# A change to a kernel

A Trainium2 kernel in Tile. Each change is traced through the code before it is run; then its result is given, and at the end why.

## The inputs

From the reference program:

~~~python
kernel_name = 'mk_flamingo_gated_d1_seqx_r8_b656b7'
~~~

The reference program's inputs, by name, type and shape:

~~~text
x: float32 [32, 100, 256]
ctx_2048: float32 [32, 1444, 256]
g_xattn: float32 [1]
g_ffn: float32 [1]
L0_xattn_Wq: float32 [256, 256]
L0_xattn_bq: float32 [256]
L0_xattn_Wk: float32 [256, 256]
L0_xattn_bk: float32 [256]
L0_xattn_Wv: float32 [256, 256]
L0_xattn_bv: float32 [256]
L0_xattn_Wo: float32 [256, 256]
L0_xattn_bo: float32 [256]
L0_ffn_Wr: float32 [256, 12]
L0_ffn_br: float32 [12]
L0_ffn_w1: float32 [12, 256, 640]
L0_ffn_b1: float32 [12, 640]
L0_ffn_w2: float32 [12, 640, 256]
L0_ffn_b2: float32 [12, 256]
L0_ffn_Wp1: float32 [256, 128]
L0_ffn_bp1: float32 [128]
L0_ffn_Wp2: float32 [128, 1]
L0_ffn_bp2: float32 [1]
~~~

## The kernel

This version passes the check below. Parts that the changes do not touch are left out, as marked.

~~~python
from contextlib import ExitStack
import concourse.bass as bass
import concourse.tile as tile
from concourse import mybir
from concourse.masks import make_identity
from concourse._compat import with_exitstack
F32 = mybir.dt.float32
I32 = mybir.dt.int32
BF16 = mybir.dt.bfloat16
AF = mybir.ActivationFunctionType
ALU = mybir.AluOpType
AX = mybir.AxisListType
PSUM = bass.MemoryType.PSUM
DATA = mybir.DependencyInfo(mybir.DependencyClass.Sync, mybir.DependencyReason.DATA)
P = 128
B, S, D, T = 32, 100, 256, 1444
NH, HD = 16, 16
E, K_TOP, DF = 12, 3, 640
EPS = 1e-5
NT = B * S
SCALE = 1.0 / HD**0.5
PIECES = [(0, 482), (482, 482), (964, 480)]
CHUNKS = [(P * i, P) for i in range(10)] + [(1280, 82), (1362, 82)]
NCH = len(CHUNKS)
VW = HD + 1
ROW = D + 1
WROW = 2 * DF + DF // P * D + DF // P + D
GROUPS = [4] * 7 + [3, 1]
FILL = 1024
FIRST_PUT = 8
NBIG, NSMALL = 37, 12
def row_bc(src, n):
    return src.rearrange("(o n) -> o n", o=1).to_broadcast([P, n])
def rsqrt_eps(nc, pool, neghalf, var, rows, n, name):
    ve = pool.tile([P, n], F32, tag="ve", name=f"ve_{name}")
    nc.vector.tensor_scalar_add(ve[:rows], var, EPS)
    rs = pool.tile([P, n], F32, tag="rstd", name=f"rstd_{name}")
    nc.gpsimd.tensor_tensor(rs[:rows], ve[:rows], neghalf[:rows, :n], ALU.pow)
    return rs
class Router:
    def __init__(self, ctx, tc, a, neghalf, ident):
        self.tc, self.nc = tc, tc.nc
        self.neghalf, self.ident = neghalf, ident
        nc = self.nc
        const = ctx.enter_context(tc.tile_pool(name="rconst", bufs=1))
        dram = ctx.enter_context(tc.tile_pool(name="rdram", bufs=1, space=bass.MemoryType.DRAM))
        self.xs = dram.tile([E * NT + 2 * P, ROW], F32, tag="xs", name="xs")
        self.acc = dram.tile([NT + 2 * P, D], F32, tag="acc", name="acc")
        self.x2 = dram.tile([B, S, D], F32, tag="x2", name="x2")
        def tile_of(name, shape, dtype=F32):
            return const.tile(shape, dtype, tag=name, name=name)
        self.wr = tile_of("wr", [P, 2, E])
        nc.sync.dma_start(self.wr, a["Wr"].rearrange("(k p) e -> p k e", p=P))
        self.br = tile_of("br", [P, E])
        nc.sync.dma_start(self.br, row_bc(a["br"], E))
        self.ones = tile_of("ones", [P, P])
        nc.gpsimd.memset(self.ones, 1.0)
        self.tri = tile_of("tri", [P, P])
        nc.gpsimd.memset(self.tri, 1.0)
        nc.gpsimd.affine_select(
            out=self.tri,
            in_=self.tri,
# ... lines 63 to 69 left out
        self.expert = tile_of("expert", [P, E])
        nc.gpsimd.iota(as_int[:, :E], pattern=[[1, E]], base=0, channel_multiplier=0)
        nc.gpsimd.tensor_copy(self.expert, as_int[:, :E])
        self.region = tile_of("region", [P, E])
        nc.gpsimd.tensor_scalar_mul(self.region, self.expert, float(NT))
        number = tile_of("number", [P, B], I32)
        nc.gpsimd.iota(number, pattern=[[S, B]], base=0, channel_multiplier=1)
        self.token = tile_of("token", [P, B])
        nc.gpsimd.tensor_copy(self.token, number)
        self.zero = tile_of("zero", [P, FILL])
        nc.gpsimd.memset(self.zero, 0.0)
        self.none = none = tile_of("none", [P, 2, ROW])
        nc.gpsimd.memset(none, 0.0)
        spare = tile_of("spare", [P, 2], I32)
        nc.gpsimd.iota(spare, pattern=[[P, 2]], base=NT, channel_multiplier=1)
        nc.gpsimd.tensor_copy(none[:, :, D], spare)
        self.total = tile_of("total", [S, 2, E])
        nc.vector.memset(self.total, 0.0)
        self.st = {}
        self.puts = []
        self.group_of = {}
        at = 0
        for g, n in enumerate(GROUPS):
            for i in range(n):
                self.group_of[at + i] = (g, i)
            at += n
    def start(self, ctx, bank):
        self.rows = ctx.enter_context(self.tc.tile_pool(name="rrows", bufs=FIRST_PUT + 6))
        self.sm = ctx.enter_context(self.tc.tile_pool(name="rsm", bufs=2))
        self.slots = ctx.enter_context(self.tc.tile_pool(name="rslots", bufs=4))
        self.bank = bank
    def clear(self, b, i):
        nc = self.nc
        n = b * NCH + i
        flat = self.xs.rearrange("r c -> (r c)").rearrange("(p f) -> p f", p=P)
        at, end = n * FILL, (E * NT + 2 * P) * ROW // P
        if at < end:
            w = min(FILL, end - at)
            nc.sync.dma_start(flat[:, at : at + w], self.zero[:, :w])
            if at + w == end:
                nc.sync.dma_start(
                    self.xs[E * NT :, :].rearrange("(h p) c -> p h c", p=P), self.none
                )
        if n < (NT + 2 * P) // P:
            nc.sync.dma_start(self.acc[n * P : (n + 1) * P, :], self.zero[:, :D])
    def norm(self, b, xt):
        nc, sm = self.nc, self.sm
        bst = sm.tile([S, 6], F32, tag="rbst", name=f"rbst_{b}")
        nc.vector.bn_stats(bst, xt)
        mv = sm.tile([S, 2], F32, tag="rmv", name=f"rmv_{b}")
        nc.vector.bn_aggr(mv, bst)
        rstd = rsqrt_eps(nc, sm, self.neghalf, mv[:, 1:2], S, 1, f"r{b}")
        xr = self.rows.tile([S, ROW], F32, tag="xr", name=f"xr_{b}")
        nc.vector.tensor_scalar(
            xr[:, :D], xt, mv[:, 0:1], rstd[:S], op0=ALU.subtract, op1=ALU.mult
        )
        nc.gpsimd.tensor_copy(xr[:, D:ROW], self.token[:S, b : b + 1])
        self.st["xr", b] = xr
    def logits(self, b, pl):
        nc = self.nc
        g, i = self.group_of[b]
        if i == 0:
            self.st["lg", g] = self.sm.tile([S, 4, E], F32, tag="lg", name=f"lg_{g}")
        xT = self.st.pop(("xT", b))
        for k in range(2):
            nc.tensor.matmul(
                pl[:S, :E],
                xT[:, k * S : (k + 1) * S],
                self.wr[:, k, :],
                start=(k == 0),
                stop=(k == 1),
            )
        nc.vector.tensor_tensor(self.st["lg", g][:, i, :], pl[:S, :E], self.br[:S], ALU.add)
    def last_of_group(self, b):
        g, i = self.group_of[b]
        return i == GROUPS[g] - 1
    def choose(self, b):
        nc, sm = self.nc, self.sm
        g, _ = self.group_of[b]
        n = GROUPS[g]
        lg = self.st.pop(("lg", g))[:, :n]
        def new(name, shape, dtype=F32):
            t = sm.tile([S, 4] + shape, dtype, tag=name, name=f"{name}_{g}")
            return t[:, :n]
        red = new("red", [1])
        nc.vector.tensor_reduce(red, lg, axis=AX.X, op=ALU.max)
        prob = new("prob", [E])
        nc.vector.tensor_tensor(prob, lg, red.to_broadcast([S, n, E]), ALU.subtract)
        nc.scalar.activation(prob, prob, AF.Exp)
        tot = new("tot", [1])
        nc.vector.tensor_reduce(tot, prob, axis=AX.X, op=ALU.add)
        nc.vector.reciprocal(tot, tot)
        nc.vector.tensor_tensor(prob, prob, tot.to_broadcast([S, n, E]), ALU.mult)
        top = new("top", [8])
        idx = new("idx", [8], mybir.dt.uint32)
        for i in range(n):
            nc.vector.max(out=top[:, i, :], in_=prob[:, i, :])
            nc.vector.max_index(idx[:, i, :], top[:, i, :], prob[:, i, :])
        idf = new("idf", [K_TOP])
        nc.vector.tensor_copy(idf, idx[:, :, :K_TOP])
        hot = new("hot", [K_TOP, E])
        nc.vector.tensor_tensor(
            hot,
            self.expert[:S].unsqueeze(1).unsqueeze(1).to_broadcast([S, n, K_TOP, E]),
            idf.unsqueeze(3).to_broadcast([S, n, K_TOP, E]),
            ALU.is_equal,
        )
        sel = new("sel", [E])
        nc.vector.tensor_reduce(
            sel, hot.rearrange("p n k e -> p n e k"), axis=AX.X, op=ALU.add
        )
        before = new("before", [E])
        total = self.total
        for i in range(n):
            nc.vector.tensor_copy(before[:, i, :], total[:, 0, :])
            nc.vector.tensor_tensor(total[:, 0, :], total[:, 0, :], sel[:, i, :], ALU.add)
        ew = new("ew", [K_TOP])
        nc.vector.tensor_tensor(
            ew, top[:, :, :K_TOP], top[:, :, 0:1].to_broadcast([S, n, K_TOP]), ALU.subtract
        )
        nc.scalar.activation(ew, ew, AF.Exp)
        nc.vector.tensor_reduce(tot, ew, axis=AX.X, op=ALU.add)
        nc.vector.reciprocal(tot, tot)
        nc.vector.tensor_tensor(ew, ew, tot.to_broadcast([S, n, K_TOP]), ALU.mult)
        hw = new("hw", [K_TOP, E])
        nc.vector.tensor_tensor(
            hw, hot, ew.unsqueeze(3).to_broadcast([S, n, K_TOP, E]), ALU.mult
        )
        part = sm.tile([S, E], F32, tag="part", name=f"part_{g}")
        nc.vector.tensor_reduce(
            part, hw.rearrange("p n k e -> p e (n k)"), axis=AX.X, op=ALU.add
        )
        nc.vector.tensor_tensor(total[:, 1, :], total[:, 1, :], part, ALU.add)
        self.st["chosen", g] = hot, sel, before
    def place(self, b):
        nc, sm = self.nc, self.sm
        g, _ = self.group_of[b]
        n = GROUPS[g]
        hot, sel, before = self.st.pop(("chosen", g))
        pr = self.bank(f"rpr_{g}")
        nc.tensor.matmul(
            pr[:S, : n * E],
            self.tri[:S, :S],
            sel.rearrange("p n e -> p (n e)"),
            start=True,
            stop=False,
        )
        nc.tensor.matmul(
            pr[:S, : n * E],
            self.ones[:S, :S],
            before.rearrange("p n e -> p (n e)"),
            start=False,
            stop=True,
        )
        row = sm.tile([S, 4, E], F32, tag="row", name=f"row_{g}")[:, :n]
        nc.vector.tensor_tensor(
            row,
            pr[:S, : n * E].rearrange("p (n e) -> p n e", e=E),
            self.region[:S].unsqueeze(1).to_broadcast([S, n, E]),
            ALU.add,
        )
        nc.vector.tensor_tensor(
            hot, hot, row.unsqueeze(2).to_broadcast([S, n, K_TOP, E]), ALU.mult
        )
        slot = sm.tile([S, 4, K_TOP], F32, tag="slot", name=f"slot_{g}")[:, :n]
        nc.vector.tensor_reduce(slot, hot, axis=AX.X, op=ALU.add)
        sl = self.slots.tile([S, 4, K_TOP], I32, tag="sl", name=f"sl_{g}")[:, :n]
        nc.vector.tensor_copy(sl, slot)
        self.st["sl", g] = sl
    def put(self, b):
        nc = self.nc
        g, _ = self.group_of[b]
        sl = self.st.pop(("sl", g))
        n = GROUPS[g]
        for i in range(n):
            xr = self.st.pop(("xr", b - n + 1 + i))
            for k in range(K_TOP):
                put = nc.gpsimd.indirect_dma_start(
                    out=self.xs,
                    out_offset=bass.IndirectOffsetOnAxis(ap=sl[:, i, k : k + 1], axis=0),
                    in_=xr,
                    in_offset=None,
                )
                self.tc.add_to_no_dep_group("puts", put.ins)
                self.tc.declare_no_dep(put.ins, group="puts", reason="rows of their own")
                self.puts.append(put.ins)
def mixture(ctx, tc, a, r, gates, out):
    nc = tc.nc
    NI = DF // P
    NBLK = NBIG + NSMALL
    ff = ctx.enter_context(tc.tile_pool(name="ff", bufs=1))
    wexp = ctx.enter_context(tc.tile_pool(name="wexp", bufs=4))
    work = ctx.enter_context(tc.tile_pool(name="work", bufs=3))
    def tile_of(name, shape, dtype=F32):
        return ff.tile(shape, dtype, tag=name, name=name)
# ... lines 265 to 280 left out
    ps_m = ctx.enter_context(tc.tile_pool(name="ps_m", bufs=1, space=PSUM))
    ps_t = ctx.enter_context(tc.tile_pool(name="ps_xt", bufs=2, space=PSUM))
    ps_h = ctx.enter_context(tc.tile_pool(name="ps_h", bufs=3, space=PSUM))
    ps_o = ctx.enter_context(tc.tile_pool(name="ps_o", bufs=2, space=PSUM))
    pc = ps_m.tile([P, 512], F32, tag="m", name="pcount")
# ... lines 286 to 294 left out
    def vec(name, dtype=F32):
        return tile_of(name, [P, E], dtype)
# ... lines 297 to 306 left out
    def prefix(dst, src):
        nc.vector.tensor_tensor_scan(dst, one, src, 0.0, op0=ALU.mult, op1=ALU.add)
# ... lines 309 to 325 left out
    scale_of = tile_of("scale_of", [P, NBLK])
    def table(at, n, lo, hi, skip, size, name):
        def wide(t):
            return t.unsqueeze(1).to_broadcast([P, n, E])
        idx = block[:, :n].unsqueeze(2).to_broadcast([P, n, E])
        own = tile_of(f"own_{name}", [P, n, E])
# ... lines 332 to 335 left out
        def pick(dst):
            nc.vector.tensor_tensor(got, got, own, ALU.mult)
            nc.vector.tensor_reduce(dst[:, at : at + n], got, axis=AX.X, op=ALU.add)
        nc.vector.tensor_tensor(got, own, wide(r.expert), ALU.mult)
        nc.vector.tensor_reduce(expert_of[:, at : at + n], got, axis=AX.X, op=ALU.add)
        first = vec(f"first_{name}")
# ... lines 342 to 361 left out
    x_row = tile_of("x_row", [P, 2, NBLK], I32)
    def rows_of(at, n):
        s = slice(at, at + n)
        nc.vector.tensor_scalar(
# ... lines 366 to 384 left out
    def halves(i):
        return 2 if i < NBIG else 1
    def gather(i):
        w = wexp.tile([P, WROW], F32, tag="w", name=f"w_{i}")
# ... lines 389 to 394 left out
        xg = work.tile([P, 2, ROW], F32, tag="xg", name=f"xg_{i}")
        for h in range(halves(i)):
# ... lines 397 to 402 left out
            if i == 0:
                for put in r.puts:
                    tc.add_manual_dep(get.ins, put.name, DATA, reason="routed rows")
        return w, xg
    def turn(i, xg):
        n = halves(i)
        pt = ps_t.tile([P, 2, 2, P], F32, tag="pt", name=f"xpt_{i}")
        for h in range(n):
            for k in range(2):
                nc.tensor.transpose(pt[:, k, h, :], xg[:, h, k * P : (k + 1) * P], r.ident)
        xT = work.tile([P, 2, 2, P], F32, tag="xT", name=f"xT_{i}")
        nc.vector.tensor_copy(xT[:, :, :n, :], pt[:, :, :n, :])
        return xT
    def layer1(i, w, xT):
        n = halves(i)
        hT = work.tile([P, NI, 2 * P], F32, tag="hT", name=f"hT_{i}")
        for j in range(NI):
            ph = ps_h.tile([P, 512], F32, tag="ph", name=f"ph_{i}_{j}")
# ... lines 421 to 432 left out
    def layer2(i, w, hT):
        n = halves(i)
        po = ps_o.tile([P, 2, D], F32, tag="po", name=f"po_{i}")
# ... lines 436 to 445 left out
    def target(i, xg):
        n = halves(i)
        to = work.tile([P, 2], I32, tag="to", name=f"to_{i}")
        nc.vector.tensor_copy(to[:, :n], xg[:, :n, D])
        return to
    behind_sent = []
    def add_up(i, w, po, to):
        n = halves(i)
        b2 = work.tile([P, D], F32, tag="b2", name=f"b2_{i}")
        nc.gpsimd.tensor_scalar_mul(b2, w[:, B2 : B2 + D], scale_of[:, i : i + 1])
        y = work.tile([P, 2, D], F32, tag="y", name=f"y_{i}")
# ... lines 457 to 465 left out
        for h in range(n):
# ... lines 467 to 475 left out
            for other in behind_sent:
                tc.add_manual_dep(send.ins, other.name, DATA, reason="sums")
            sent.append(send.ins)
        behind_sent[:] = sent
    AHEAD = 2
    got = {i: gather(i) for i in range(AHEAD)}
    xTs = {0: turn(0, got[0][1])}
    behind = None
    for i in range(NBLK):
        w, xg = got.pop(i)
        to = target(i, xg)
# ... lines 487 to 493 left out
        behind = i, w, layer2(i, w, hT), to
# ... lines 495 to 499 left out
    for q in range(0, B, 4):
        load = nc.sync.dma_start(acc[:, q : q + 4, :], rows[:, q : q + 4, :])
        for other in behind_sent:
            tc.add_manual_dep(load.ins, other.name, DATA, reason="sums")
# ... lines 504 to 506 left out
    pp = ps_m.tile([P, 512], F32, tag="m", name="pp")
# ... lines 508 to 517 left out
    pt = ps_m.tile([P, 512], F32, tag="m", name="ppt")
# ... lines 519 to 524 left out
    ph = ps_m.tile([P, 512], F32, tag="m", name="pgate")
# ... lines 526 to 537 left out
    pz = ps_m.tile([P, 512], F32, tag="m", name="pz")
    nc.tensor.matmul(pz[:S, :B], wide2, hid, start=True, stop=True)
    fac = tile_of("fac", [S, B])
    nc.scalar.activation(fac, pz[:S, :B], AF.Sigmoid, bias=bp2[:S])
    nc.vector.tensor_scalar(fac, fac, 0.7, -0.8, op0=ALU.is_gt, op1=ALU.mult)
    nc.vector.tensor_scalar(fac, fac, 1.0, gates[:S, 1:2], op0=ALU.add, op1=ALU.mult)
    out_t = out.rearrange("b s d -> s b d")
    for q in range(0, B, 4):
        for b in range(q, q + 4):
            nc.vector.scalar_tensor_tensor(
# ... lines 548 to 551 left out
                op0=ALU.mult,
                op1=ALU.add,
            )
        nc.sync.dma_start(out_t[:, q : q + 4, :], x2[:, q : q + 4, :])
@with_exitstack
def flamingo_block(ctx: ExitStack, tc: tile.TileContext, a: dict, out: bass.AP):
    nc = tc.nc
    const = ctx.enter_context(tc.tile_pool(name="const", bufs=1))
    def load_const(name, shape, src, pool=const):
        t = pool.tile(shape, F32, tag=name, name=name)
        nc.sync.dma_start(t, src)
        return t
    ident = const.tile([P, P], F32, tag="ident", name="ident")
    make_identity(nc, ident)
    neghalf = const.tile([P, 1], F32, tag="neghalf", name="neghalf")
    nc.gpsimd.memset(neghalf, -0.5)
    wq = load_const("wq", [P, 2, D], a["wq"].rearrange("(k p) f -> p k f", p=P))
    wk = load_const("wk", [P, 2, D], a["wk"].rearrange("(k p) f -> p k f", p=P))
    wv = load_const("wv", [P, 2, D], a["wv"].rearrange("(k p) f -> p k f", p=P))
    bq = load_const("bq", [P, 4], a["bq"])
    bk = load_const("bk", [P, 2], a["bk"])
    bv = load_const("bv", [P, 4], a["bv"])
    bo = load_const("bo", [P, D], row_bc(a["bo"], D))
    wo = load_const("wo", [P, 4, D], a["wo"])
    gates = const.tile([P, 2], F32, tag="gates", name="gates")
    nc.sync.dma_start(gates[:, 0:1], row_bc(a["g_xattn"], 1))
    nc.sync.dma_start(gates[:, 1:2], row_bc(a["g_ffn"], 1))
    nc.scalar.activation(gates, gates, AF.Tanh)
    bqs = const.tile([P, 4], F32, tag="bqs", name="bqs")
    nc.vector.tensor_scalar_mul(bqs, bq, SCALE)
    own = load_const("own", [P, 2], a["own"])
    nc.vector.tensor_scalar_mul(own, own, SCALE)
    router = Router(ctx, tc, a, neghalf, ident)
    with ExitStack() as att:
        ctxp = att.enter_context(tc.tile_pool(name="ctxp", bufs=2))
        ktp = att.enter_context(tc.tile_pool(name="ktp", bufs=3))
        etp = att.enter_context(tc.tile_pool(name="etp", bufs=3))
        qp = att.enter_context(tc.tile_pool(name="qp", bufs=3))
        sm = att.enter_context(tc.tile_pool(name="sm", bufs=2))
        xp = att.enter_context(tc.tile_pool(name="xp", bufs=4))
        fixed = att.enter_context(tc.tile_pool(name="fixed", bufs=1))
        ps_r = att.enter_context(tc.tile_pool(name="ps_r", bufs=3, space=PSUM))
        ps_av = att.enter_context(tc.tile_pool(name="ps_av", bufs=1, space=PSUM))
        ps_m = att.enter_context(tc.tile_pool(name="ps_m", bufs=1, space=PSUM))
        st: dict = {}
        def bank(name):
            return ps_m.tile([P, 512], F32, tag="m", name=name)
        def pair(name):
            return [
                ps_r.tile([P, 2, 512], F32, tag="r", name=f"{name}_{i}") for i in range(2)
            ]
        vs = [fixed.tile([P, NCH, NH, VW], F32, tag=f"v{i}", name=f"v{i}") for i in range(2)]
        for v in vs:
            nc.gpsimd.memset(v[:, :, :, HD:VW], 1.0)
        mts = [
            fixed.tile([S, 4, 4, 32], F32, tag=f"mt{i}", name=f"mt{i}") for i in range(2)
        ]
        for mt in mts:
            nc.gpsimd.memset(mt, 0.0)
        ones3 = fixed.tile([P, P], BF16, tag="ones3", name="ones3")
        nc.gpsimd.memset(ones3, 1.0)
        spread = fixed.tile([P, P], F32, tag="spread", name="spread")
        for r in range(4):
            at = 32 * r + HD
            nc.vector.tensor_copy(
                spread[:, 32 * r : 32 * r + 32], ident[:, at : at + 1].to_broadcast([P, 32])
            )
        av = ps_av.tile([P, 4, S], F32, tag="av", name="av")
        nc.vector.memset(av, 0.0)
        bvb = fixed.tile([P, 4, S], F32, tag="bvb", name="bvb")
        nc.vector.tensor_copy(bvb, bv.unsqueeze(2).to_broadcast([P, 4, S]))
        pb = bank("pbo")
        for s in range(4):
            nc.tensor.matmul(
                pb[:S, :D], bvb[:, s, :], wo[:, s, :], start=(s == 0), stop=(s == 3)
            )
        gbo = fixed.tile([S, D], F32, tag="gbo", name="gbo")
        nc.vector.tensor_tensor(gbo, pb[:S, :D], bo[:S], ALU.add)
        nc.vector.tensor_scalar_mul(gbo, gbo, gates[:S, 0:1])
        def load_batch(b):
            ct = ctxp.tile([P, 2, T], F32, tag="ct", name=f"ct_{b}")
            for k in range(2):
                nc.sync.dma_start(ct[:, k, :], a["ctxT"][b, k * P : (k + 1) * P, :])
            xt = xp.tile([S, D], F32, tag="xt", name=f"xt_{b}")
            nc.sync.dma_start(xt, a["x"][b])
            st["ct", b], st["x", b] = ct, xt
        def q_norm(b):
            xt = st["x", b]
            bst = sm.tile([S, 6], F32, tag="bst", name=f"bst_{b}")
            nc.vector.bn_stats(bst, xt)
            mv = sm.tile([S, 2], F32, tag="mv", name=f"mv_{b}")
            nc.vector.bn_aggr(mv, bst)
            rstd = rsqrt_eps(nc, sm, neghalf, mv[:, 1:2], S, 1, f"a{b}")
            xn = sm.tile([S, D], F32, tag="xn", name=f"xn_{b}")
            nc.vector.tensor_scalar(
                xn, xt, mv[:, 0:1], rstd[:S], op0=ALU.subtract, op1=ALU.mult
            )
            st["xn", b] = xn
        def turns(bq, bx):
            rows = [st.pop(("xn", bq)) if bq is not None else None]
            rows.append(router.st["xr", bx] if bx is not None else None)
            pt = bank(f"pxn_{bq}_{bx}")
            for n, t in enumerate(rows):
                for k in range(2) if t is not None else ():
                    at = (2 * n + k) * S
                    nc.tensor.transpose(
                        pt[:, at : at + S], t[:, k * P : (k + 1) * P], ident[:S, :S]
                    )
            xnT = sm.tile([P, 4 * S], F32, tag="xnT", name=f"xnT_{bq}_{bx}")
            lo, hi = 0 if bq is not None else 2 * S, 4 * S if bx is not None else 2 * S
            nc.scalar.copy(xnT[:, lo:hi], pt[:, lo:hi])
            if bq is not None:
                st["xnT", bq] = xnT[:, : 2 * S]
            if bx is not None:
                router.st["xT", bx] = xnT[:, 2 * S :]
        def projections(bq, bx):
            pq = bank(f"pq_{bq}_{bx}")
            if bq is not None:
                xnT = st.pop(("xnT", bq))
                for gg in range(2):
                    for k in range(2):
                        nc.tensor.matmul(
                            pq[:, gg * S : (gg + 1) * S],
                            wq[:, k, gg * P : (gg + 1) * P],
                            xnT[:, k * S : (k + 1) * S],
                            start=(k == 0),
                            stop=(k == 1),
                        )
            if bx is not None:
                router.logits(bx, pq[:, 2 * S :])
            if bq is None:
                return
            qT = qp.tile([P, 4, S], F32, tag="qT", name=f"qT_{bq}")
            for p in range(2):
                nc.vector.scalar_tensor_tensor(
                    qT[:, p::2, :],
                    pq[:, : 2 * S].rearrange("p (g t) -> p g t", g=2),
                    own[:, p : p + 1],
                    bqs[:, p::2].unsqueeze(2).to_broadcast([P, 2, S]),
                    op0=ALU.mult,
                    op1=ALU.add,
                )
            st["q", bq] = qT
        def k_proj(b, i):
            if i == 0:
                st["k", b] = ktp.tile([P, 2, T], F32, tag="kT", name=f"kT_{b}")
            kT = st["k", b]
            gg, j = divmod(i, 3)
            p0, w = PIECES[j]
            pk = bank(f"pk_{b}_{i}")
            for k in range(2):
                nc.tensor.matmul(
                    pk[:, :w],
                    wk[:, k, gg * P : (gg + 1) * P],
                    st["ct", b][:, k, p0 : p0 + w],
                    start=(k == 0),
                    stop=(k == 1),
                )
            nc.scalar.activation(
                kT[:, gg, p0 : p0 + w], pk[:, :w], AF.Identity, bias=bk[:, gg : gg + 1]
            )
        def v_proj(b, i):
            v = vs[b % 2]
            pv = bank(f"pv_{b}_{i}")
            for n in range(2):
                t0, tn = CHUNKS[2 * i + n]
                for k in range(2):
                    nc.tensor.matmul(
                        pv[:tn, n * D : (n + 1) * D],
                        st["ct", b][:, k, t0 : t0 + tn],
                        wv[:, k, :],
                        start=(k == 0),
                        stop=(k == 1),
                    )
            tn = CHUNKS[2 * i][1]
            nc.scalar.copy(
                v[:tn, 2 * i : 2 * i + 2, :, :HD],
                pv[:tn].rearrange("p (n h d) -> p n h d", n=2, d=HD),
            )
        def scores(b, i):
            if i == 0:
                st["mx", b] = sm.tile([S, 4, 4, 3], F32, tag="mx", name=f"mx_{b}")
            s, j = divmod(i, 3)
            p0, w = PIECES[j]
            tiles = pair(f"ps_{b}_{i}")
            for r in range(4):
                rows = slice(32 * r, 32 * r + 32)
                nc.tensor.matmul(
                    tiles[r // 2][:S, r % 2, :w],
                    st["q", b][rows, s, :],
                    st["k", b][rows, s // 2, p0 : p0 + w],
                    start=True,
                    stop=True,
                )
            for n in range(2):
                nc.vector.tensor_reduce(
                    st["mx", b][:, s, 2 * n : 2 * n + 2, j],
                    tiles[n][:S, :, :w],
                    axis=AX.X,
                    op=ALU.max,
                )
        def maxima(b):
            mt = mts[b % 2]
            negm = sm.tile([S, 4, 4], F32, tag="negm", name=f"negm_{b}")
            nc.vector.tensor_reduce(
                negm, st.pop(("mx", b)), axis=AX.X, op=ALU.max, negate=True
            )
            for i in range(2):
                part = sm.tile([S, 4, 4], BF16, tag=f"part{i}", name=f"part{i}_{b}")
                nc.vector.tensor_copy(part, negm)
                nc.vector.tensor_copy(mt[:, :, :, i], part)
                rest = mt[:, :, :, 2] if i else negm
                nc.vector.tensor_tensor(rest, negm, part, ALU.subtract)
        def maxima_turn(b):
            pm = bank(f"pm_{b}")
            for s in range(4):
                nc.tensor.transpose(
                    pm[:, s * S : (s + 1) * S],
                    mts[b % 2][:, s].rearrange("p r j -> p (r j)"),
                    ident[:S, :S],
                )
            mrow = sm.tile([P, 4 * S], BF16, tag="mrow", name=f"mrow_{b}")
            nc.vector.tensor_copy(mrow, pm[:, : 4 * S])
            st["m", b] = mrow
        def weights(b, c):
# ... lines 777 to 799 left out
            eT = etp.tile([P, 4, 4 * S], F32, tag="eT", name=f"eT_{b}_{c}")
            for n in range(2):
                nc.scalar.activation(
                    eT[:tn, 2 * n : 2 * n + 2, :], tiles[n][:tn, :, : 4 * S], AF.Exp
                )
            st["e", b, c] = eT
        def attend(b, c):
            tn = CHUNKS[c][1]
            eT = st.pop(("e", b, c))
            for s in range(4):
                for r in range(4):
                    h = 8 * (s // 2) + 2 * r + s % 2
                    nc.tensor.matmul(
                        av[32 * r : 32 * r + VW, s, :],
                        vs[b % 2][:tn, c, h, :],
                        eT[:tn, r, s * S : (s + 1) * S],
                        start=(c == 0 and s == 0),
                        stop=(c == NCH - 1),
                        skip_group_check=True,
                    )
        def take(b):
            avs = sm.tile([P, 4 * S], F32, tag="avs", name=f"avs_{b}")
            nc.scalar.copy(avs, av.rearrange("p s t -> p (s t)"))
            st["avs", b] = avs
            xb = sm.tile([S, D], F32, tag="xb", name=f"xb_{b}")
            nc.gpsimd.tensor_tensor(xb, st.pop(("x", b)), gbo, ALU.add)
            st["xb", b] = xb
        def divide(b):
            avs = st.pop(("avs", b))
            pr = bank(f"pr_{b}")
            nc.tensor.matmul(pr[:, : 4 * S], spread, avs, start=True, stop=True)
            rT = sm.tile([P, 4 * S], F32, tag="rT", name=f"rT_{b}")
            nc.scalar.copy(rT, pr[:, : 4 * S])
            nc.vector.reciprocal(rT, rT)
            cT = sm.tile([P, 4, S], F32, tag="cT", name=f"cT_{b}")
            nc.vector.tensor_tensor(cT.rearrange("p s t -> p (s t)"), avs, rT, ALU.mult)
            st["c", b] = cT
        def project(b):
            cT = st.pop(("c", b))
            po = bank(f"po_{b}")
            for s in range(4):
                nc.tensor.matmul(
                    po[:S, :D], cT[:, s, :], wo[:, s, :], start=(s == 0), stop=(s == 3)
                )
            xo = residual(b)
            nc.vector.scalar_tensor_tensor(
                xo, po[:S, :D], gates[:S, 0:1], st.pop(("xb", b)), op0=ALU.mult, op1=ALU.add
            )
            return xo
        router.start(att, bank)
        def residual(b):
            return xp.tile([S, D], F32, tag="xo", name=f"xo_{b}")
        def behind(b, i):
            if b < 0:
                return
            if i == 1:
                divide(b)
            if i == 2:
                xo = project(b)
                nc.sync.dma_start(router.x2[b], xo)
                router.norm(b, xo)
            if i == 7 and router.last_of_group(b):
                router.choose(b)
            if i == 9 and router.last_of_group(b):
                router.place(b)
                if b >= FIRST_PUT:
                    router.put(b)
            if b == FIRST_PUT and i == 9:
                for at in range(b):
                    if router.last_of_group(at):
                        router.put(at)
        LEAD = 2
        load_batch(0)
        q_norm(0)
        turns(0, None)
        projections(0, None)
        load_batch(1)
        for i in range(6):
            k_proj(0, i)
            v_proj(0, i)
        for i in range(NCH):
            scores(0, i)
        q_norm(1)
        turns(1, None)
        projections(1, None)
        for i in range(6):
            k_proj(1, i)
        maxima(0)
        for i in range(LEAD):
            scores(1, i)
        maxima_turn(0)
        for b in range(B):
            for i in range(NCH):
                sb, si = divmod(NCH * (b + 1) + i + LEAD, NCH)
                if sb < B:
                    scores(sb, si)
                if i < 6:
                    if b + 1 < B:
                        v_proj(b + 1, i)
                elif b + 2 < B:
                    k_proj(b + 2, i - 6)
                weights(b, i)
                if i > 0:
                    attend(b, i - 1)
                elif b > 0:
                    attend(b - 1, NCH - 1)
                    take(b - 1)
                nq = b + 2 if b + 2 < B else None
                nx = b - 1 if b > 0 else None
                if i == 5 and (nq, nx) != (None, None):
                    turns(nq, nx)
                if i == 7 and (nq, nx) != (None, None):
                    projections(nq, nx)
                behind(b - 1, i)
                router.clear(b, i)
                if b + 2 < B:
                    if i == 0:
                        load_batch(b + 2)
                    if i == 3:
                        q_norm(b + 2)
                if b + 1 < B:
                    if i == NCH - LEAD:
                        maxima(b + 1)
                    if i == NCH - 1:
                        maxima_turn(b + 1)
        attend(B - 1, NCH - 1)
        take(B - 1)
        for i in range(NCH):
            if i == 5:
                turns(None, B - 1)
            if i == 7:
                projections(None, B - 1)
            behind(B - 1, i)
    mixture(ctx, tc, a, router, gates, out)
def kernel(**inputs):
    import numpy as np
    import concourse.bacc as bacc
    from concourse.bass_utils import run_bass_kernel_spmd
    f = {k: np.asarray(v) for k, v in inputs.items()}
    xa, fn = "L0_xattn_", "L0_ffn_"
    def by_rows(w):
        w = w.reshape((2, 4, 2, HD) + w.shape[1:])
        w = np.moveaxis(w, [1, 3, 0, 2], [0, 1, 2, 3])
        w = np.pad(w, [(0, 0), (0, 32 - HD)] + [(0, 0)] * (w.ndim - 2))
        return w.reshape((P, 4) + w.shape[4:])
    def by_slots(w):
        w = w.reshape(w.shape[:-1] + (2, 4, 2, HD))
        out = np.zeros(w.shape[:-4] + (2, 2) + w.shape[-3:], w.dtype)
        for p in range(2):
            out[..., :, p, :, p, :] = w[..., :, :, p, :]
        return out.reshape(w.shape[:-4] + (4 * P,))
    def blocks(w):
        return w.reshape(E, -1, P, w.shape[2]).transpose(0, 2, 1, 3).reshape(E, P, -1)
    experts = np.concatenate(
        [
            blocks(f[fn + "w1"]),
            blocks(f[fn + "w2"]),
            f[fn + "b1"].reshape(E, -1, P).transpose(0, 2, 1),
            np.broadcast_to(f[fn + "b2"][:, None, :], (E, P, D)),
        ],
        axis=2,
# ... lines 961 to 985 left out
    for name, v in arrays.items():
        v = np.ascontiguousarray(v)
        feed[f"in_{name}"] = v
        aps[name] = nc.dram_tensor(
            f"in_{name}", v.shape, mybir.dt.from_np(v.dtype), kind="ExternalInput"
        ).ap()
    out = nc.dram_tensor("out_x", (B, S, D), F32, kind="ExternalOutput").ap()
# ... lines 993 to 997 left out
~~~

## The check

Each version is built for the chip and then run in the instruction-level simulator with its race detector on. The run must end, and the outputs must be finite and agree with the reference within bounds. A version can fail by a data race, a semaphore race, a deadlock, NaN or inf, wrong values, a read of memory that it has not written, or a refusal by the build. The simulator fills memory that was never written with NaN and refuses most reads of bytes that still belong to an earlier tile. Tile gives a tile its slot at its first write; tiles of one tag take their slots in the order in which the code first writes them, while other ready work may be reordered; a deadlock over slots is found when the kernel is built.

## Change 1, to the kernel above

~~~diff
--- before.py
+++ after.py
@@ -49,10 +49,9 @@
         self.x2 = dram.tile([B, S, D], F32, tag="x2", name="x2")
         def tile_of(name, shape, dtype=F32):
             return const.tile(shape, dtype, tag=name, name=name)
+        self.a = a
         self.wr = tile_of("wr", [P, 2, E])
-        nc.sync.dma_start(self.wr, a["Wr"].rearrange("(k p) e -> p k e", p=P))
         self.br = tile_of("br", [P, E])
-        nc.sync.dma_start(self.br, row_bc(a["br"], E))
         self.ones = tile_of("ones", [P, P])
         nc.gpsimd.memset(self.ones, 1.0)
         self.tri = tile_of("tri", [P, P])
@@ -93,6 +92,10 @@
             for i in range(n):
                 self.group_of[at + i] = (g, i)
             at += n
+    def load(self):
+        nc, a = self.nc, self.a
+        nc.sync.dma_start(self.wr, a["Wr"].rearrange("(k p) e -> p k e", p=P))
+        nc.sync.dma_start(self.br, row_bc(a["br"], E))
     def start(self, ctx, bank):
         self.rows = ctx.enter_context(self.tc.tile_pool(name="rrows", bufs=FIRST_PUT + 6))
         self.sm = ctx.enter_context(self.tc.tile_pool(name="rsm", bufs=2))
@@ -120,10 +123,11 @@
         nc.vector.bn_aggr(mv, bst)
         rstd = rsqrt_eps(nc, sm, self.neghalf, mv[:, 1:2], S, 1, f"r{b}")
         xr = self.rows.tile([S, ROW], F32, tag="xr", name=f"xr_{b}")
+        nc.gpsimd.tensor_copy(xr[:, D:ROW], self.token[:S, b : b + 1])
+        yield
         nc.vector.tensor_scalar(
             xr[:, :D], xt, mv[:, 0:1], rstd[:S], op0=ALU.subtract, op1=ALU.mult
         )
-        nc.gpsimd.tensor_copy(xr[:, D:ROW], self.token[:S, b : b + 1])
         self.st["xr", b] = xr
     def logits(self, b, pl):
         nc = self.nc
@@ -156,6 +160,7 @@
         prob = new("prob", [E])
         nc.vector.tensor_tensor(prob, lg, red.to_broadcast([S, n, E]), ALU.subtract)
         nc.scalar.activation(prob, prob, AF.Exp)
+        yield
         tot = new("tot", [1])
         nc.vector.tensor_reduce(tot, prob, axis=AX.X, op=ALU.add)
         nc.vector.reciprocal(tot, tot)
@@ -178,16 +183,17 @@
         nc.vector.tensor_reduce(
             sel, hot.rearrange("p n k e -> p n e k"), axis=AX.X, op=ALU.add
         )
+        ew = new("ew", [K_TOP])
+        nc.vector.tensor_tensor(
+            ew, top[:, :, :K_TOP], top[:, :, 0:1].to_broadcast([S, n, K_TOP]), ALU.subtract
+        )
+        nc.scalar.activation(ew, ew, AF.Exp)
+        yield
         before = new("before", [E])
         total = self.total
         for i in range(n):
             nc.vector.tensor_copy(before[:, i, :], total[:, 0, :])
             nc.vector.tensor_tensor(total[:, 0, :], total[:, 0, :], sel[:, i, :], ALU.add)
-        ew = new("ew", [K_TOP])
-        nc.vector.tensor_tensor(
-            ew, top[:, :, :K_TOP], top[:, :, 0:1].to_broadcast([S, n, K_TOP]), ALU.subtract
-        )
-        nc.scalar.activation(ew, ew, AF.Exp)
         nc.vector.tensor_reduce(tot, ew, axis=AX.X, op=ALU.add)
         nc.vector.reciprocal(tot, tot)
         nc.vector.tensor_tensor(ew, ew, tot.to_broadcast([S, n, K_TOP]), ALU.mult)
@@ -565,24 +571,30 @@
     make_identity(nc, ident)
     neghalf = const.tile([P, 1], F32, tag="neghalf", name="neghalf")
     nc.gpsimd.memset(neghalf, -0.5)
-    wq = load_const("wq", [P, 2, D], a["wq"].rearrange("(k p) f -> p k f", p=P))
-    wk = load_const("wk", [P, 2, D], a["wk"].rearrange("(k p) f -> p k f", p=P))
-    wv = load_const("wv", [P, 2, D], a["wv"].rearrange("(k p) f -> p k f", p=P))
-    bq = load_const("bq", [P, 4], a["bq"])
-    bk = load_const("bk", [P, 2], a["bk"])
-    bv = load_const("bv", [P, 4], a["bv"])
-    bo = load_const("bo", [P, D], row_bc(a["bo"], D))
-    wo = load_const("wo", [P, 4, D], a["wo"])
-    gates = const.tile([P, 2], F32, tag="gates", name="gates")
-    nc.sync.dma_start(gates[:, 0:1], row_bc(a["g_xattn"], 1))
-    nc.sync.dma_start(gates[:, 1:2], row_bc(a["g_ffn"], 1))
-    nc.scalar.activation(gates, gates, AF.Tanh)
-    bqs = const.tile([P, 4], F32, tag="bqs", name="bqs")
-    nc.vector.tensor_scalar_mul(bqs, bq, SCALE)
-    own = load_const("own", [P, 2], a["own"])
-    nc.vector.tensor_scalar_mul(own, own, SCALE)
+    def tile_of(name, shape):
+        return const.tile(shape, F32, tag=name, name=name)
+    wk, wq, wv = (tile_of(n, [P, 2, D]) for n in ("wk", "wq", "wv"))
+    bq, own, bk = tile_of("bq", [P, 4]), tile_of("own", [P, 2]), tile_of("bk", [P, 2])
+    bqs = tile_of("bqs", [P, 4])
+    bv, bo, wo = tile_of("bv", [P, 4]), tile_of("bo", [P, D]), tile_of("wo", [P, 4, D])
+    gates = tile_of("gates", [P, 2])
+    def first_loads():
+        nc.sync.dma_start(wk, a["wk"].rearrange("(k p) f -> p k f", p=P))
+        nc.scalar.dma_start(wq, a["wq"].rearrange("(k p) f -> p k f", p=P))
+        nc.scalar.dma_start(bk, a["bk"])
+        nc.scalar.dma_start(bq, a["bq"])
+        nc.scalar.dma_start(own, a["own"])
+        nc.scalar.dma_start(wv, a["wv"].rearrange("(k p) f -> p k f", p=P))
+    def later_loads():
+        nc.sync.dma_start(bv, a["bv"])
+        nc.sync.dma_start(wo, a["wo"])
+        nc.sync.dma_start(bo, row_bc(a["bo"], D))
+        nc.sync.dma_start(gates[:, 0:1], row_bc(a["g_xattn"], 1))
+        nc.sync.dma_start(gates[:, 1:2], row_bc(a["g_ffn"], 1))
     router = Router(ctx, tc, a, neghalf, ident)
-    with ExitStack() as att:
+    E_T = mybir.EngineType
+    ordered = {E_T.PE, E_T.DVE, E_T.Activation, E_T.SP}
+    with ExitStack() as att, tc.manual_schedule(engines=ordered):
         ctxp = att.enter_context(tc.tile_pool(name="ctxp", bufs=2))
         ktp = att.enter_context(tc.tile_pool(name="ktp", bufs=3))
         etp = att.enter_context(tc.tile_pool(name="etp", bufs=3))
@@ -611,29 +623,41 @@
         ones3 = fixed.tile([P, P], BF16, tag="ones3", name="ones3")
         nc.gpsimd.memset(ones3, 1.0)
         spread = fixed.tile([P, P], F32, tag="spread", name="spread")
-        for r in range(4):
-            at = 32 * r + HD
-            nc.vector.tensor_copy(
-                spread[:, 32 * r : 32 * r + 32], ident[:, at : at + 1].to_broadcast([P, 32])
-            )
         av = ps_av.tile([P, 4, S], F32, tag="av", name="av")
-        nc.vector.memset(av, 0.0)
-        bvb = fixed.tile([P, 4, S], F32, tag="bvb", name="bvb")
-        nc.vector.tensor_copy(bvb, bv.unsqueeze(2).to_broadcast([P, 4, S]))
-        pb = bank("pbo")
-        for s in range(4):
-            nc.tensor.matmul(
-                pb[:S, :D], bvb[:, s, :], wo[:, s, :], start=(s == 0), stop=(s == 3)
-            )
         gbo = fixed.tile([S, D], F32, tag="gbo", name="gbo")
-        nc.vector.tensor_tensor(gbo, pb[:S, :D], bo[:S], ALU.add)
-        nc.vector.tensor_scalar_mul(gbo, gbo, gates[:S, 0:1])
+        def constants():
+            for r in range(4):
+                at = 32 * r + HD
+                nc.vector.tensor_copy(
+                    spread[:, 32 * r : 32 * r + 32], ident[:, at : at + 1].to_broadcast([P, 32])
+                )
+            nc.vector.memset(av, 0.0)
+            nc.scalar.activation(gates, gates, AF.Tanh)
+        def output_bias():
+            bvb = fixed.tile([P, 4, S], F32, tag="bvb", name="bvb")
+            nc.vector.tensor_copy(bvb, bv.unsqueeze(2).to_broadcast([P, 4, S]))
+            pb = bank("pbo")
+            for s in range(4):
+                nc.tensor.matmul(
+                    pb[:S, :D], bvb[:, s, :], wo[:, s, :], start=(s == 0), stop=(s == 3)
+                )
+            nc.vector.tensor_tensor(gbo, pb[:S, :D], bo[:S], ALU.add)
+            nc.vector.tensor_scalar_mul(gbo, gbo, gates[:S, 0:1])
         def load_batch(b):
-            ct = ctxp.tile([P, 2, T], F32, tag="ct", name=f"ct_{b}")
-            for k in range(2):
-                nc.sync.dma_start(ct[:, k, :], a["ctxT"][b, k * P : (k + 1) * P, :])
             xt = xp.tile([S, D], F32, tag="xt", name=f"xt_{b}")
             nc.sync.dma_start(xt, a["x"][b])
+            if b == 0:
+                first_loads()
+            ct = ctxp.tile([P, 2, T], F32, tag="ct", name=f"ct_{b}")
+            if b == 0:
+                for p0, w in PIECES:
+                    for k in range(2):
+                        nc.sync.dma_start(
+                            ct[:, k, p0 : p0 + w], a["ctxT"][b, k * P : (k + 1) * P, p0 : p0 + w]
+                        )
+            else:
+                for k in range(2):
+                    nc.sync.dma_start(ct[:, k, :], a["ctxT"][b, k * P : (k + 1) * P, :])
             st["ct", b], st["x", b] = ct, xt
         def q_norm(b):
             xt = st["x", b]
@@ -642,6 +666,7 @@
             mv = sm.tile([S, 2], F32, tag="mv", name=f"mv_{b}")
             nc.vector.bn_aggr(mv, bst)
             rstd = rsqrt_eps(nc, sm, neghalf, mv[:, 1:2], S, 1, f"a{b}")
+            yield
             xn = sm.tile([S, D], F32, tag="xn", name=f"xn_{b}")
             nc.vector.tensor_scalar(
                 xn, xt, mv[:, 0:1], rstd[:S], op0=ALU.subtract, op1=ALU.mult
@@ -692,13 +717,13 @@
                     op1=ALU.add,
                 )
             st["q", bq] = qT
-        def k_proj(b, i):
+        def k_proj(b, i, pk=None):
             if i == 0:
                 st["k", b] = ktp.tile([P, 2, T], F32, tag="kT", name=f"kT_{b}")
             kT = st["k", b]
             gg, j = divmod(i, 3)
             p0, w = PIECES[j]
-            pk = bank(f"pk_{b}_{i}")
+            pk = bank(f"pk_{b}_{i}") if pk is None else pk
             for k in range(2):
                 nc.tensor.matmul(
                     pk[:, :w],
@@ -830,7 +855,10 @@
             nc.tensor.matmul(pr[:, : 4 * S], spread, avs, start=True, stop=True)
             rT = sm.tile([P, 4 * S], F32, tag="rT", name=f"rT_{b}")
             nc.scalar.copy(rT, pr[:, : 4 * S])
-            nc.vector.reciprocal(rT, rT)
+            for half in (slice(0, 2 * S), slice(2 * S, 4 * S)):
+                yield
+                nc.vector.reciprocal(rT[:, half], rT[:, half])
+            yield
             cT = sm.tile([P, 4, S], F32, tag="cT", name=f"cT_{b}")
             nc.vector.tensor_tensor(cT.rearrange("p s t -> p (s t)"), avs, rT, ALU.mult)
             st["c", b] = cT
@@ -849,45 +877,76 @@
         router.start(att, bank)
         def residual(b):
             return xp.tile([S, D], F32, tag="xo", name=f"xo_{b}")
+        parts: dict = {}
+        def part(name, b, make):
+            if (name, b) not in parts:
+                parts[name, b] = make()
+            next(parts[name, b], None)
         def behind(b, i):
-            if b < 0:
+            if i == 0 and b > 0 and router.last_of_group(b - 1):
+                router.place(b - 1)
+                if b - 1 >= FIRST_PUT:
+                    router.put(b - 1)
+            if b < 0 or b >= B:
                 return
-            if i == 1:
-                divide(b)
-            if i == 2:
+            if 1 <= i <= 4:
+                part("divide", b, lambda: divide(b))
+            if i == 5:
                 xo = project(b)
                 nc.sync.dma_start(router.x2[b], xo)
-                router.norm(b, xo)
-            if i == 7 and router.last_of_group(b):
-                router.choose(b)
-            if i == 9 and router.last_of_group(b):
-                router.place(b)
-                if b >= FIRST_PUT:
-                    router.put(b)
+                parts["norm", b] = router.norm(b, xo)
+            if i in (5, 6):
+                part("norm", b, None)
+            if i in (8, 9, 11) and router.last_of_group(b):
+                part("choose", b, lambda: router.choose(b))
             if b == FIRST_PUT and i == 9:
                 for at in range(b):
                     if router.last_of_group(at):
                         router.put(at)
+        def turn_and_project(bq, bx, i):
+            if (bq, bx) == (None, None):
+                return
+            if i == 7:
+                turns(bq, bx)
+            if i == 8:
+                projections(bq, bx)
         LEAD = 2
         load_batch(0)
-        q_norm(0)
+        part("q", 0, lambda: q_norm(0))
+        nc.vector.tensor_scalar_mul(own, own, SCALE)
+        nc.vector.tensor_scalar_mul(bqs, bq, SCALE)
+        part("q", 0, None)
+        load_batch(1)
+        later_loads()
+        router.load()
+        first = [ps_r.tile([P, 2, 512], F32, tag="r", name=f"pk_first_{i}") for i in range(2)]
+        k_proj(0, 0, first[0][:, 0, :])
+        k_proj(0, 1, first[0][:, 1, :])
         turns(0, None)
+        k_proj(0, 2, first[1][:, 0, :])
         projections(0, None)
-        load_batch(1)
-        for i in range(6):
-            k_proj(0, i)
-            v_proj(0, i)
+        fill = [(k_proj, 0, i) for i in range(3, 6)]
+        fill += [(v_proj, 0, i) for i in range(6)]
+        fill += [(k_proj, 1, i) for i in range(3)]
         for i in range(NCH):
             scores(0, i)
-        q_norm(1)
-        turns(1, None)
-        projections(1, None)
-        for i in range(6):
-            k_proj(1, i)
+            proj, at, n = fill[i]
+            proj(at, n)
+            if i == 1:
+                constants()
+            if i in (2, 3):
+                part("q", 1, lambda: q_norm(1))
+            if i == 5:
+                turns(1, None)
+            if i == 7:
+                projections(1, None)
         maxima(0)
-        for i in range(LEAD):
-            scores(1, i)
+        k_proj(1, 3)
+        scores(1, 0)
+        k_proj(1, 4)
         maxima_turn(0)
+        scores(1, 1)
+        k_proj(1, 5)
         for b in range(B):
             for i in range(NCH):
                 sb, si = divmod(NCH * (b + 1) + i + LEAD, NCH)
@@ -904,19 +963,18 @@
                 elif b > 0:
                     attend(b - 1, NCH - 1)
                     take(b - 1)
-                nq = b + 2 if b + 2 < B else None
-                nx = b - 1 if b > 0 else None
-                if i == 5 and (nq, nx) != (None, None):
-                    turns(nq, nx)
-                if i == 7 and (nq, nx) != (None, None):
-                    projections(nq, nx)
+                turn_and_project(
+                    b + 2 if b + 2 < B else None, b - 1 if b > 0 else None, i
+                )
                 behind(b - 1, i)
                 router.clear(b, i)
+                if b == 0 and i == 2:
+                    output_bias()
                 if b + 2 < B:
                     if i == 0:
                         load_batch(b + 2)
-                    if i == 3:
-                        q_norm(b + 2)
+                    if i in (3, 4):
+                        part("q", b + 2, lambda: q_norm(b + 2))
                 if b + 1 < B:
                     if i == NCH - LEAD:
                         maxima(b + 1)
@@ -925,11 +983,9 @@
         attend(B - 1, NCH - 1)
         take(B - 1)
         for i in range(NCH):
-            if i == 5:
-                turns(None, B - 1)
-            if i == 7:
-                projections(None, B - 1)
+            turn_and_project(None, B - 1, i)
             behind(B - 1, i)
+        behind(B, 0)
     mixture(ctx, tc, a, router, gates, out)
 def kernel(**inputs):
     import numpy as np
~~~

### Trace

**1. Hunks, in order.**
- `Router.__init__`: `self.a = a`; the DMAs of `wr` and `br` leave. A new `load` holds them.
- `norm`: the Pool copy into column D of `xr` comes first, then `yield`, then the DVE write of `xr[:, :D]`.
- `choose`: two `yield`s; `ew` and its Exp move ahead of `before`/`total`.
- Constants: tiles by `tile_of`; DMAs in `first_loads` (SP and Activation queues) and `later_loads` (SP). The scaling of `own`/`bqs` and the Tanh move.
- `tc.manual_schedule` with PE, DVE, Activation and SP ordered; Pool is not.
- `constants`, `output_bias`: setup of `spread`, `av`, `gates`, `gbo`.
- `load_batch`: `xt` first; `ct_0` in pieces.
- `q_norm`, `divide` become generators. `k_proj` takes an optional `pk`, at first from tag `r`.
- `behind`, `turn_and_project`, prologue and tail: new index positions.

**2. Generators: is each driven to its end?** `part` makes the generator once and calls `next` once per call.
- `q_norm` has one yield and needs two calls. q 0 gets two, around the `own` scaling; q 1 gets i=2,3; q b+2 gets i=3,4.
- `divide` has yields before each half and one after. i=1 does matmul and copy, i=2 columns 0:200, i=3 columns 200:400, i=4 `cT`. `project` is at i=5, so `st["c", b]` exists.
- `norm` has one yield, called at i=5 and 6. `st["xr", b]` is set at 6 and `turns` reads it at 7.
- `choose` has two yields and gets i=8, 9, 11. All callers go through `part`.

**3. Does `choose` see complete logits?** At i=8 `turn_and_project` comes before `behind`, so `projections(…, b-1)` writes the last column group of `lg`, and `choose(b-1)` follows. Segment three at i=11 sets `chosen`; `place(b - 1)` follows in the next trip's `behind(b, 0)`. For token group end 3: logits in loop 4, placement in loop 5, i=0. The last: `choose(31)` in the tail, then `behind(B, 0)` reaches `place(31)` and `put(31)` before `b >= B` returns. End 30: `choose` in loop 31, `place` and `put` at tail i=0. `tot` is consumed by the prob multiply before its reuse for `ew`; the moved `ew` reads only `top`.

**4. Puts and `xr` slots.** Can an `xr` tile be needed while all 14 slots are held? `xr_n` is first written in loop n+1, i=5. Groups 0 and 1 are put in loop 9, i=9, after `place(7)` at loop 9, i=0. Then 0..8 are live, nine of 14. End 11 is put at loop 13, i=0, with 8..11 live. `sl` has four slots and at most two wait. Are the cleared rows older? xs takes 38656*257/128 = 77614 columns, so n=0..75, the last in loop 6; acc takes 27 clears. The first put comes in loop 9, behind those traced DMA writes. Every put still enters `self.puts`, the tail's too, before `mixture`. The gather lines are partly left out and unchanged.

**5. New writers before readers.** `first_loads` runs in `load_batch(0)`, before `own`/`bqs` scaling and `k_proj(0,0)`. `wv` precedes the first `v_proj` at prologue i=3. `router.load()` precedes the first `logits` in loop 1. `later_loads` precedes the Tanh in `constants` (prologue i=1) and `output_bias` (loop 0, i=2). `gbo` is first read by `take(0)` in loop 1, i=0. `spread` is first read by `divide(0)` in loop 1. The `av` memset precedes `attend(0,0)` in loop 0, i=1; rows 17..31 of each quadrant therefore hold written zeros when `take` copies the whole tile.

**6. Ordered engines: does a slot wait for a reader placed later on the same stream?** This would be a deadlock.
- `m`, one buffer: `pxn`, `pq`, `pk`, `pv`, `pm`, `pr`, `po`, `rpr`, `pbo` are each written and evacuated before the next `bank` is written. No yield lies between `pr` and its `rT` copy.
- `r`, three buffers: `pk_first_0` holds k 0 and 1 in separate banks, `pk_first_1` holds k 2, all read by Activation before `scores(0,0)`. Its second tile takes slot 0, already evacuated. Later pairs are reduced at once in `scores`; the head of `weights` is left out, but the printed tail reads both tiles.
- `ct`, two: `ct_{b+2}` at loop b, i=0 takes `ct_b`, whose last reader was `v_proj(b,5)` in loop b-1, or prologue i=8 for b=0. `xt`, four: `xt_{b+2}` follows `take(b-2)`.
- `kT`, three: `kT_{b+2}` at i=6 replaces `kT_{b-1}`, whose batch's `weights` ended in loop b-1. `qT_{b+2}` at i=8 likewise.
- `mx`, two: at i=10 `scores(b+2,0)` takes the slot of `mx_b`, read by `maxima(b)` a loop earlier.
- `eT`, three: one tile waits for the next trip's `attend`. `avs`, `rT`, `xb`, `xn`, `xnT`: each is used up within its loop.
- `hot`/`sel`/`before`: `hot_8` comes at tail i=9, after `place(30)` at i=0.

**7. Prologue indices.** `fill` has 3+6+3=12 entries, equal to NCH. `k_proj(0,3..5)` sit at i=0..2; `scores(0,6)` first needs gg=1. `turns(1)` at i=5 follows q 1's second part at 3; `projections(1)` at 7 precedes `scores(1,0)`. That reads piece 0 of kT_1, written at i=9; `scores(1,1)` reads piece 1, from i=10. Loop 0: `scores(1,2)` reads piece 2, `scores(1,6)` at i=4 reads gg=1, done by `k_proj(1,3..5)`. In the main loop `scores(b+2,0)` at i=10 follows `projections` at 8 and `k_proj(b+2,0)` at 6.

**8. Shared V buffer.** In loop b, i=0, `v_proj(b+1,0)` writes chunks 0 and 1 of the same buffer from which `attend(b-1,11)` reads chunk 11. Those are disjoint; chunk 11 is overwritten at i=5, a tracked write after read.

**9. PSUM and engine legality.** r 3×2 banks, `av` 1, `m` 1: eight. `pk_first[:, 0, :]` is one 2 KiB bank; Activation may read one bank while PE writes the other, and the Trainium skill's PSUM page ties collisions to the same bank and quadrant. In `attend`, each of four r matmuls with start clears its own quadrant's bits, as that page describes, and columns s>0 then overwrite. Plain DMAs from the Activation queue are HWDGE, allowed by the skill's DMA page; none casts. The moved Pool copy touches only SBUF: `xr`, `token`. SBUF does not grow.

**10. Pool unordered.** The Pool write of column D now gives `xr` its slot; DVE writes other columns, and the put reads both through tracked dependencies. The pow between the `q_norm` parts has traced producers and consumers, so a later Pool position only delays DVE.

**11. Names.** Main-body `at, n` from `fill` are not captured: the helpers bind their own. `part` in `maxima` is a local tile and does not hide the helper elsewhere.

**12. Weighing.** No fault follows from these steps. The riskiest new access is the slot and order chain under fixed PE/DVE order, above all `place` reading `chosen` one loop later; `i in (8, 9, 11)` together with `behind(B, 0)` closes it. What remains is the ordering mode's own behaviour together with the unprinted part of `weights`. The forecast is a pass.

Verdict before the run: it passes the check (chance of passing: 88 in 100).

### Result

The version passed the check. It also gave the right result on a Trainium2 chip.

## Why change 1 passed

A near version read memory that it had not written, or went out of bounds:

~~~text
RuntimeError: Attempt to read data for psum tensor av_153 (id: 1) accessed memory that's partially uninitialized
~~~

From that version to this one:

~~~diff
--- before.py
+++ after.py
@@ -632,4 +632,5 @@
                     spread[:, 32 * r : 32 * r + 32], ident[:, at : at + 1].to_broadcast([P, 32])
                 )
+            nc.vector.memset(av, 0.0)
             nc.scalar.activation(gates, gates, AF.Tanh)
         def output_bias():
~~~

The place that could most easily have broken is the accumulator `av`. `attend` writes only `av[32 * r : 32 * r + VW, s, :]`. With `VW` 17, the last 15 rows of each 32-row group (offsets 17 to 31) get no matmul output. Yet `take` copies the whole tile: `nc.scalar.copy(avs, av.rearrange("p s t -> p (s t)"))`. Those rows need another writer.

The change removes the memset from the setup and places `nc.vector.memset(av, 0.0)` in `constants()`. The prologue calls that at `i == 1`, ahead of `attend(0, 0)` at i=1 of the first main trip and `take(0)` one trip later. No later instruction dirties the rows, so one memset serves all 32 batches. It cannot erase a sum either, since it is traced before the first accumulation and Tile makes that matmul wait for it.

The near version lacks exactly that line. Its message names `av_153` as a psum tensor that is "partially uninitialized", which fits written rows beside unwritten ones. The message does not print the reader; it is likely the copy in `take`. The rule that every byte such a copy reads must have been written comes from the message and the stated check. The memset also keeps `spread` and `wo` from meeting arbitrary values in these rows. What a chip would give without it was not run.

The trace in hindsight. Step 5 decided it: it places the memset before `attend(0,0)` and says that rows 17..31 of each quadrant hold written zeros when `take` copies. That is the cause shown by the near version. Step 12 instead ranked `place` reading `chosen` one trip later as the riskiest access; that chain holds too, by `i in (8, 9, 11)` and `behind(B, 0)`. Step 6 rested in part on the unprinted head of `weights`, and step 12 left the behaviour of the ordering mode open; the pass settles both for this program. The chip run gave the right result as well.

To carry over. When setup of a PSUM accumulator moves into a helper, compare the rows that the matmuls write with the rows that the evacuation copies, and find the write that covers the rest, traced before the first accumulation.
